# A change to a kernel

A Trainium2 kernel in raw Bass. Each change is traced through the code before it is run; then its result is given, and at the end why.

## The inputs

From the reference program:

~~~python
kernel_name = 'mk_gnn_preln_d4_gnn_r8_87c4cf'
~~~

The reference program's inputs, by name, type and shape:

~~~text
x: float32 [6250, 128]
src: int32 [206250]
dst: int32 [206250]
edge_attr_128: float32 [206250, 128]
edge_attr_2: float32 [206250, 2]
edge_weight: float32 [206250]
L1_gnn_mW1: float32 [258, 128]
L1_gnn_mb1: float32 [128]
L1_gnn_mW2: float32 [128, 128]
L1_gnn_mb2: float32 [128]
L1_gnn_uW1: float32 [256, 128]
L1_gnn_ub1: float32 [128]
L1_gnn_uW2: float32 [128, 128]
L1_gnn_ub2: float32 [128]
L1_gnn_gamma: float32 [128]
L1_gnn_beta: float32 [128]
L2_gnn_weight: float32 [128, 128]
L2_gnn_bias: float32 [128]
L3_gnn_W1: float32 [3, 128, 128]
L3_gnn_b1: float32 [3, 128]
L3_gnn_g1: float32 [3, 128]
L3_gnn_be1: float32 [3, 128]
L3_gnn_W2: float32 [3, 128, 128]
L3_gnn_b2: float32 [3, 128]
L3_gnn_g2: float32 [3, 128]
L3_gnn_be2: float32 [3, 128]
~~~

## The kernel

This version passes the check below. Parts that the changes do not touch are left out, as marked.

~~~python
from contextlib import ExitStack
import concourse.bass as bass
from concourse import mybir
FP32 = mybir.dt.float32
I32 = mybir.dt.int32
ALU = mybir.AluOpType
ACT = mybir.ActivationFunctionType
ENG = mybir.EngineType
NODES = 6250
EDGES = 206250
F = 128
P = 128
BLOCKS = -(-NODES // P)
# ... lines 14 to 16 left out
SG = -(-(TILES + BLOCKS - 1) // P)
TROWS = SG * P
STEPS = TROWS
U = 16
QUAD = 4
# ... lines 22 to 25 left out
PARTS = 3
KA = 2 * PARTS * PARTS
STAGED = 1 + 4 * BODIES
EPS = 1e-5
FAR = 1 << 20
LAYERS = 3
CHUNK = 4
CHUNKS = BLOCKS // CHUNK
C1 = CHUNKS + 1
WN = 2
WCOLS = WN * BLOCKS
WPB = P // WN
WINDOWS = BLOCKS * WPB
WG = -(-WINDOWS // P)
QW = 4
RING = 4
GROUPS = WPB // QW
# ... lines 43 to 49 stand in the diff
RUN = HALF + 1
SUP = 2 * P
SUPS = TROWS * P // SUP
WCH = 5
WGC = WG // WCH
SPECIAL = TROWS
assert WCH * WGC == WG and BODIES * U == STEPS and CHUNKS * CHUNK + 1 == BLOCKS and CHUNKS % 2 == 0 and TROWS >= TILES
def build_gnn(nc, x, rec, dst_rows, ends, sup_ends, attr128, attr2, mW1, mb1, mW2, mb2, uW1, ub1, uW2, ub2, gamma, beta,
              W2g, bias2g, L3W1T, L3b1, L3g1, L3be1, L3W2T, L3b2, L3g2, L3be2, out):
    ctx = ExitStack()
    with ctx:
        def sb(name, shape, dt=FP32):
            return ctx.enter_context(nc.sbuf_tensor(name, shape, dt))
        def sem(name):
            return ctx.enter_context(nc.semaphore(name))
        flag_tab = nc.dram_tensor("flag_tab", (1, 1), I32).ap()
        weight_mat = nc.dram_tensor("weight_mat", (BLOCKS, P, NP), FP32).ap()
        count_mat = nc.dram_tensor("count_mat", (BLOCKS, P, NP), BF16).ap()
        step_tab = nc.dram_tensor("step_tab", (2, AHEAD + TROWS), I32).ap()
        body_tab = nc.dram_tensor("body_tab", (2, BODIES + 1, 32), I32).ap()
# ... lines 70 to 73 left out
        X = sb("X", [P, BLOCKS, F])
        H = sb("H", [P, BLOCKS, F])
        ACC = sb("ACC", [P, BLOCKS, 2 * F + 1])
        T1 = sb("T1", [P, BLOCKS, F])
        BIG = sb("BIG", [P, 2 * NP])
        HT = BIG[:, 0:NP]
        T2 = BIG[:, NP:2 * NP]
        def of_big(at, n):
            return BIG[:, at:at + n], at + n
        G_, at = of_big(0, U * F)
        HE_, at = of_big(at, U * (2 * F + 1))
        DT_, at = of_big(at, 2 * QUAD * P)
        D_, at = of_big(at, U * P)
        RELB_, at = of_big(at, U * P // 2)
        A18_, at = of_big(at, U * P // 2)
        assert at <= 2 * NP
        G = G_.rearrange("p (s f) -> p s f", f=F)
        HE = HE_.rearrange("p (s f) -> p s f", f=2 * F + 1)
        DT = DT_.rearrange("p (s f) -> p s f", f=QUAD * P)
        D = [D_[:, k * P:(k + 1) * P] for k in range(U)]
# ... lines 94 to 97 left out
        REL = REL_WT[:, 0:TROWS]
        WT = REL_WT[:, TROWS:2 * TROWS]
        IDX = sb("IDX", [P, QUADS, QUAD], I32)
        T1f = T1[:, :, :].rearrange("p b f -> p (b f)")
        ACCf = ACC[:, :, :].rearrange("p b f -> p (b f)")
        LO = T1f[:, 0:WINDOWS // 2].bitcast(BF16)
        CODE = T1f[:, WINDOWS // 2:WINDOWS].bitcast(BF16)
        WW = BIG[:, 2 * NP - WINDOWS:2 * NP]
        TD = ACCf[:, 0:WG * SUP]
        RB = ACCf[:, 0:WG * WN * RUN * 3].rearrange("p (g j c r) -> p g j c r", j=WN, c=RUN, r=3)
        TJ = BIG[:, 0:WGC * SUPS].rearrange("p (k c) -> p k c", c=SUPS)
        DLBI = BIG[:, WGC * SUPS:(WGC + 1) * SUPS].bitcast(I32)
        DLB = BIG[:, (WGC + 1) * SUPS:(WGC + 2) * SUPS]
        LOF = BIG[:, 0:WG * P].rearrange("p (g j c) -> p g j c", j=WN, c=HALF)
        CODEF = BIG[:, WG * P:2 * WG * P].rearrange("p (g j c) -> p g j c", j=WN, c=HALF)
        WF = T1f[:, NP - WG * P:NP].rearrange("p (g j c) -> p g j c", j=WN, c=HALF)
        def hots(flat, slots, c):
            return flat.bitcast(BF16).rearrange("p (s k w c) -> p s k w c", s=HSLOTS, k=slots, w=HW)
        OA_, at = of_big(NP, HSLOTS * HW * P // 2)
        OR_, at = of_big(at, HSLOTS * HW * WPAD // 2)
        WST_, at = of_big(at, 2 * (2 + PARTS) * WPB * 2)
        assert at <= 2 * NP - WINDOWS
        OW_ = T1f[:, WINDOWS:WINDOWS + HSLOTS * PARTS * HW * WPAD // 2]
        assert WINDOWS + HSLOTS * PARTS * HW * WPAD // 2 <= NP
        OA, OR, OW = hots(OA_, 1, P), hots(OR_, 1, WPAD), hots(OW_, PARTS, WPAD)
        WST = WST_.bitcast(BF16).rearrange("p (a k w j) -> p a k w j", a=2, k=2 + PARTS, w=WPB)
        RELH0 = WG * WN * RUN * 3
        RELH = ACCf[:, RELH0:RELH0 + TROWS // 2].bitcast(BF16).rearrange("p (g c) -> p g c", c=P)
        AT = T1f[:, NP - SG * 2 * P:NP]
        ATv = AT.rearrange("p (g e c) -> p g e c", e=P, c=2)
        PT = BIG[:, 2 * NP - SG * PARTS * P:2 * NP].bitcast(BF16).rearrange("p (g k e) -> p g k e", k=2 * PARTS, e=P)
        WB = [ACCf[:, k * NP:(k + 1) * NP] for k in range(2)]
        CB = [HT.bitcast(BF16)[:, k * NP:(k + 1) * NP] for k in range(2)]
        WIN = [BIG[:, k * NP:(k + 1) * NP] for k in range(2)]
        HP = BIG[:, 0:3 * NP // 2].bitcast(BF16).rearrange("p (b k f) -> p b k f", k=3, f=F)
        CIN = [BIG[:, 3 * NP // 2:2 * NP].bitcast(BF16), REL_WT[:, 0:NP // 2].bitcast(BF16)]
# ... lines 134 to 136 left out
        iotai = T1[:, 1, :].bitcast(I32)
# ... lines 138 to 142 left out
        wpart = [sb(f"wpart{k}", [P, F], BF16) for k in range(PARTS)]
        wmask = sb("wmask", [P, PARTS + 1])
# ... lines 145 to 158 left out
        w2i = sb("w2i", [P, WG], I32)
        wnode = sb("wnode", [P, WN, WG])
        tw = sb("tw", [P, WG])
        twi = sb("twi", [P, WG], I32)
        wstart = sb("wstart", [P, WN, WG], I32)
        held = sb("held", [P, WN, WG])
        over = sb("over", [P, WG])
        flag = sb("flag", [1, 1], I32)
        WS = sb("WS", [P, 2, WPB])
        iotab = sb("iotab", [P, P], BF16)
        iotab1 = sb("iotab1", [P, P], BF16)
        thr = sb("thr", [P, BLOCKS - 1])
        thrb = sb("thrb", [P, BLOCKS - 1])
        dlasti = sb("dlasti", [P, SG], I32)
        dlast = sb("dlast", [P, SG])
        svec = sb("svec", [P, SG])
        sveci = sb("sveci", [P, SG], I32)
# ... lines 176 to 179 left out
        tsi = sb("tsi", [P, SG], I32)
        bsi = sb("bsi", [P, SG], I32)
        esi = sb("esi", [P, SG], I32)
        es2i = sb("es2i", [P, SG], I32)
        ST = sb("ST", [P, BLOCKS, 6])
        MV = sb("MV", [P, BLOCKS, 2])
        rstd = sb("rstd", [P, BLOCKS])
        nmr = sb("nmr", [P, BLOCKS])
        rcnt = sb("rcnt", [P, BLOCKS])
        cn = sb("cn", [P, BLOCKS])
        RS = BIG[:, 2 * NP - SG * 3 * P:2 * NP].rearrange("p (g c r) -> p g c r", c=P, r=3)
# ... lines 191 to 197 stand in the diff
        dlast_in = sem("dlast_in")
        cmp_ready, tau_ready, steps_ready = sem("cmp_ready"), sem("tau_ready"), sem("steps_ready")
        step_rows_out, regs_in = sem("step_rows_out"), sem("step_regs_in")
        rows_gathered, rel_ready = sem("step_rows_gathered"), sem("rel_rows_ready")
        turned, turn_copied = sem("step_rows_turned"), sem("step_table_copied")
# ... lines 203 to 234 left out
        hot_ready, hot_plain = sem("window_onehots_ready"), sem("window_plain_onehots_ready")
        part_staged = sem("block_weight_part_staged")
        group_ps, group_out, count_out = sem("group_in_psum"), sem("group_weights_copied"), sem("group_counts_copied")
# ... lines 238 to 240 left out
        wsum_ps, wsum_used, csum_ps, osum_ready = sem("dense_sum_ready"), sem("dense_sum_used"), sem("count_sum_ready"), sem("out_sum_ready")
# ... lines 242 to 260 left out
        def pipeline(eng, lag, values, position):
            got = values(0, U)
            for q in range(QUADS):
                position(0, q, got, lambda part, q=q: q >= part)
            with eng.Fori(1, BODIES) as i:
                got = values(i, U)
                for q in range(QUADS):
                    position(i, q, got, lambda part: True)
            if lag:
                got = values(BODIES, lag * QUAD)
                for q in range(lag):
                    position(BODIES, q, got, lambda part, q=q: q < part)
        def wait_alone(eng, signal, value):
            eng.wait_ge(signal, value)
            eng.sem_inc(waits_passed, 1)
# ... lines 276 to 279 left out
        def registers(engine, row, i, top, lag=0, n=U):
            _, values = nc.values_load_multi_w_load_instructions(
                row[bass.ds(i, 1), AHEAD - lag:AHEAD - lag + n], engines=[engine], min_val=0, max_val=top,
                skip_runtime_bounds_check_because="computed on the chip, at most the last block or tile")
# ... lines 284 to 288 left out
        def bank(pair, par, nb):
            return PS[pair + par][:, 0:nb * P]
        def bank3(pair, par, nb):
            return bank(pair, par, nb).rearrange("p (b f) -> p b f", f=F)
# ... lines 293 to 297 left out
        def staggered(eng, stages):
# ... lines 299 to 302 left out
                        body(b - lag, (b - lag) % 2, (b - lag) // 2)
            for b in range(2 * head):
                apart(b)
            with eng.Fori(head, BLOCKS // 2) as i:
                for u in range(2):
                    for lag, body in stages:
                        body(i * 2 + (u - lag), (u - lag) % 2, i + (u - lag) // 2)
            for b in range(BLOCKS - 1, BLOCKS + max(lag for lag, _ in stages)):
                apart(b)
        def again(v):
            return not isinstance(v, int) or v >= 2
        def flag_of(engine, eng):
            eng.wait_ge(flag_out, 16)
            return nc.values_load(flag_tab[0:1, 0:1], engines=[engine], min_val=0, max_val=P * WG)
        def two_ways(eng, overfull, dense, general):
            with eng.If(overfull == 0):
                dense()
            with eng.Else():
# ... lines 321 to 324 left out
        block = ctx.enter_context(nc.Block())
        @block.sync
        def _(sp):
            sp.dma_start(DLBI, sup_ends.broadcast_to([P, SUPS])).then_inc(dlb_in, 16)
            sp.dma_start(dlasti[:, :], ends).then_inc(dlast_in, 16)
            sp.dma_start(X[:, 0:BLOCKS - 1, :], x[0:(BLOCKS - 1) * P, :].rearrange("(b p) f -> p b f", p=P)).then_inc(x_in, 16)
            sp.wait_ge(acc_ready, 1)
            sp.dma_start(X[0:LAST, BLOCKS - 1, :], x[(BLOCKS - 1) * P:NODES, :]).then_inc(x_in, 16)
            for to, of in ((mW1s[:, 0:F], mW1[0:F, :]), (mW1s[:, F:2 * F], mW1[F:2 * F, :]),
                           *((wc[j * 6 + c * 3:j * 6 + c * 3 + 3, :], mW1[2 * F + c:2 * F + c + 1, :].broadcast_to([3, F])) for j in range(PARTS) for c in range(2)),
# ... lines 335 to 339 left out
                if to.tensor is wc:
                    sp.wait_ge(a18_clear, 1)
                sp.dma_start(to, of).then_inc(weights_in, 16)
# ... lines 343 to 349 left out
                sp.dma_start(body_tab[k, 0:BODIES, 0:AHEAD], step_tab[k, 0:STEPS].rearrange("(i u) -> i u", u=U)[:, 0:AHEAD]).then_inc(regs_in, 16)
                sp.dma_start(body_tab[k, 0:BODIES, AHEAD:AHEAD + U], step_tab[k, AHEAD:AHEAD + STEPS].rearrange("(i u) -> i u", u=U)).then_inc(regs_in, 16)
                sp.dma_start(body_tab[k, BODIES:BODIES + 1, 0:AHEAD], step_tab[k:k + 1, STEPS:STEPS + AHEAD]).then_inc(regs_in, 16)
            sp.wait_ge(relh_ready, 1)
            sp.dma_start(rel_tab[0, :].rearrange("(g p c) -> p g c", p=P, c=P), RELH).then_inc(rel_out, 16)
            sp.wait_ge(flag_ready, 1)
# ... lines 356 to 362 stand in the diff
                block_pairs(sp, store_block)
                sp.wait_ge(mat_out[0], 32 * 25)
                sp.wait_ge(mat_out[1], 32 * 24)
            def load_weights(base):
                def body(b, par, i):
# ... lines 368 to 370 left out
            def load_counts(l):
                sp.wait_ge(wsum_used, 2 * BLOCKS + 2)
# ... lines 373 to 386 left out
            two_ways(sp, overfull, store_blocks, lambda: general_table(H, h_ready, C1))
# ... lines 388 to 399 left out
            with sp.Fori(0, LAYERS) as l:
                wait_alone(sp, layer_used, l)
                wait_alone(sp, gelu_done, l * BLOCKS)
                for to, of in ((lw1[:, :], L3W1T[bass.ds(l * F, F), :]), (lw2[:, :], L3W2T[bass.ds(l * F, F), :]),
# ... lines 404 to 407 left out
                    sp.dma_start(to, of).then_inc(layer_in, 16)
                sp.wait_ge(slots_free, STEPS + U)
                sp.wait_ge(h_ready, 4 * C1)
                two_ways(sp, overfull, lambda: load_counts(l), lambda: general_table(H, gelu_done, l * BLOCKS))
            sp.wait_ge(out_ready, 1)
            node_store(sp, out, X, out_stored)
            sp.wait_ge(out_stored, 32)
        @block.gpsimd
        def _(pool):
# ... lines 417 to 425 left out
            pool.iota(w2i[:, :], pattern=[[WN * P, WG]], base=0, channel_multiplier=WN).then_inc(consts, 1)
            def chunk_of(j):
                return range(j * WGC, (j + 1) * WGC)
            for j in range(WCH):
                pool.wait_ge(tw_ready, j + 1)
                for g in chunk_of(j):
                    pool.indirect_dma_start(TD[:, g * SUP:(g + 1) * SUP].bitcast(I32), None, dst_rows, bass.IndirectOffsetOnAxis(ap=twi[:, g:g + 1], axis=0)
# ... lines 433 to 447 left out
            pool.sem_inc(slots_free, U)
            pool.sem_inc(general_slots, SLOTS)
            pool.wait_ge(wcopied, WCOPIES)
            def staged_block(b, par, i):
                at = bass.ds(b * WPB, WPB)
# ... lines 453 to 457 left out
                pool.tensor_copy(WST[:, par, 2, :, :], over4(WW[:, at])).then_inc(part_staged, 1)
                wait_alone(pool, part_staged, b * 5 + 1)
                pool.tensor_tensor(WS[:, 0, :], WW[:, at], first(2), ALU.subtract).then_inc(part_staged, 1)
# ... lines 461 to 467 left out
                pool.sem_inc(ws_ready, 1)
# ... lines 469 to 475 left out
            def gathers(table, at, staged, slots, done):
                stage(0, 0, staged)
                with pool.Fori(0, BODIES) as i:
                    for q in range(QUADS):
                        stage(i * U + (q + 1) * QUAD, (q + 1) % QUADS, staged)
                        pool.wait_ge(staged, at * STAGED + (i * 4 + q + 1))
                        wait_alone(pool, slots, at * STEPS + (i * U + (q + 1) * QUAD))
# ... lines 483 to 486 left out
                wait_alone(pool, staged, (at + 1) * STAGED)
            def general(at):
                wait_alone(pool, general_out, (at + 1) * 32)
                gathers(tables[0], at, general_staged, general_slots, general_gathered)
            nothing = lambda: pool.sem_inc(waits_passed, 1)
# ... lines 492 to 501 left out
            pool.sem_inc(idx_free, 1)
# ... lines 503 to 508 left out
        def _(act):
            for s in copied:
                if s not in (q_sb, agg_sb, o_sb, sup_sb):
                    act.sem_inc(s, 1)
# ... lines 513 to 515 left out
            def relu_norm(n):
                act.wait_ge(norm_ready, n)
                def body(c, nb, par):
                    for j in range(nb):
                        b = c * CHUNK + j
                        last = act.activation(H[:, b, :], X[:, b, :], ACT.Relu, bias=nmr[:, bass.ds(b, 1)], scale=rstd[:, bass.ds(b, 1)])
                    last.then_inc(h_ready, 1)
                chunks(act, body)
            def copy_out(ready, done, to, pair, func=ACT.Copy, base=0, as_blocks=False, **kw):
                def body(c, nb, par):
                    act.wait_ge(ready, base + c + 1)
                    if as_blocks:
                        act.activation(blk(to, c, nb), bank3(pair, par, nb), func, **kw).then_inc(done, 1)
                    else:
                        act.activation(cols(to, c, nb), bank(pair, par, nb), func, **kw).then_inc(done, 1)
# ... lines 531 to 534 left out
            for k in range(3 * SG):
                act.wait_ge(turned, k + 1)
                act.activation((SRC, REL, WT)[k % 3][:, k // 3 * P:(k // 3 + 1) * P], PS[k % 4][:, 0:P], ACT.Copy).then_inc(turn_copied, 1)
            act.activation(RELH, RELF, ACT.Copy).then_inc(relh_ready, 1)
            act.wait_ge(at_gathered, 16 * SG)
            for k in range(PARTS - 1):
                if k:
                    act.wait_ge(at_rest, 2 * k)
                for c in range(2):
                    act.activation(PT[:, :, c * PARTS + k, :], ATv[:, :, :, c], ACT.Copy).then_inc(at_high, 1)
            act.wait_ge(at_rest, 2 * (PARTS - 1))
            for j in range(PARTS):
                act.dma_start(at_tab[:, j * 2 * PARTS:(j + 1) * 2 * PARTS, :].rearrange("(g p) k e -> p g (k e)", p=P),
                              PT.rearrange("p g k e -> p g (k e)")).then_inc(at_out, 16)
            act.wait_ge(at_out, 16 * PARTS)
            act.wait_ge(step_rows_out, 48)
            for k in range(WCOPIES):
# ... lines 552 to 558 stand in the diff
                act.wait_ge(mat_out[par], i * 32)
# ... lines 560 to 569 stand in the diff
                act.wait_ge(mat_out[1], 32 * 24)
            act.wait_ge(rel_out, 16)
            overfull = flag_of(ENG.Activation, act)
            two_ways(act, overfull, copied_blocks, lambda: act.sem_inc(waits_passed, 1))
            stds(2)
            relu_norm(2)
# ... lines 576 to 578 left out
            def stage(col, q):
                act.activation(IDX[:, q, :], SRC[:, bass.ds(col, QUAD)], ACT.Copy).then_inc(staged, 1)
# ... lines 581 to 597 left out
            act.wait_ge(at_out, 16 * PARTS)
# ... lines 599 to 615 left out
            def parts(l):
                def first(c, nb, par):
                    act.activation(HP[:, bass.ds(c * CHUNK, nb), 0, :], blk(H, c, nb), ACT.Copy).then_inc(part1, 1)
                def second(c, nb, par):
                    act.wait_ge(part2, l * C1 + c + 1)
                    act.activation(HP[:, bass.ds(c * CHUNK, nb), 1, :], ACC[:, bass.ds(c * CHUNK, nb), 0:F], ACT.Copy).then_inc(part3, 1)
# ... lines 622 to 625 left out
            with act.Fori(0, LAYERS) as l:
                done = lambda v: l * BLOCKS + (v + 1)
                def turned_sum(v, par, _):
# ... lines 629 to 631 left out
                    act.activation(NB_OT[par], PS[2][:, 0:P], ACT.Copy).then_inc(oT_sb, 1)
# ... lines 633 to 643 left out
                def layer_out(v, par, _):
                    act.wait_ge(yn_ready, done(v))
                    act.activation(H[:, v, :], NB_Y[par], ACT.Gelu).then_inc(gelu_done, 1)
                two_ways(act, overfull, lambda: parts(l), lambda: act.sem_inc(waits_passed, 1))
# ... lines 648 to 650 left out
        def _(pe):
            pe.wait_ge(consts, 5)
            pe.wait_ge(fill_ready, 2)
            for g in range(SG):
                pe.wait_ge(cmp_ready, g + 1)
                mm = pe.matmul(PS[7][:, 0:BLOCKS - 1], ones[:, :], cmp[:, g, :], start=(g == 0), stop=(g == SG - 1))
            mm.then_inc(tau_ready, 1)
# ... lines 658 to 663 left out
            for k in range(WCOPIES):
# ... lines 665 to 668 left out
                for g in range(k // 3 * 4, min(k // 3 * 4 + 4, WG)):
                    of = (LOF, CODEF, WF)[k % 3][:, g, :, :].rearrange("p j c -> p (j c)")
                    mm = pe.transpose(PS[k % 4][:, g % 4 * P:(g % 4 + 1) * P], of, ident[:, :])
                mm.then_inc(wturned, 1)
            pe.wait_ge(over_ready, 1)
            pe.matmul(PS[7][0:1, 0:1], ones[:, 0:1], over[:, 0:1], start=True, stop=True).then_inc(over_ps, 1)
            pe.wait_ge(flag_out, 16)
            pe.wait_ge(wcopied, WCOPIES)
            pe.sem_inc(group_ps, RING)
            def windows(b, par, products):
                for q in range(GROUPS):
                    g, half = q // 2, q % 2
                    pe.wait_ge(hot_ready, (b + 2) * HOTS + g + 1)
                    pe.wait_ge(count_out, b * GROUPS + q + 1)
# ... lines 683 to 700 stand in the diff
                            mm = pe.matmul(PS[2 + par][:, 0:F], WB[par][:, h * P:(h + 1) * P], H[:, h, :], start=(h == 0), stop=(h == BLOCKS - 1))
                        if q == GROUPS - 1:
                            mm.then_inc(wsum_ps, 1)
                assert (GROUPS - lead) * share // 2 == BLOCKS
                return some
            def built_blocks():
                windows(0, 0, lambda q: None)
                with pe.Fori(0, BLOCKS // 2) as i:
                    windows(i * 2 + 1, 1, block_products(i * 2, 0))
                    windows(i * 2 + 2, 0, block_products(i * 2 + 1, 1))
                last = block_products(BLOCKS - 1, 0)
                for q in range(GROUPS):
                    last(q)
            overfull = flag_of(ENG.PE, pe)
            def weight_products(base, array):
                def body(b, par, i):
                    pe.wait_ge(wblk_in[par], (i + 1) * 16)
                    pe.wait_ge(wsum_used, base * BLOCKS + b + 1)
                    for h in range(BLOCKS):
                        mm = pe.matmul(PS[par][:, 0:F], WIN[par][:, h * P:(h + 1) * P], array[:, h, :], start=(h == 0), stop=(h == BLOCKS - 1))
                    mm.then_inc(wsum_ps, 1)
                block_pairs(pe, body)
            def step_sums(at):
                with pe.Fori(0, BODIES) as i:
                    for u in range(U):
                        pe.wait_ge(general_gathered[u % SLOTS], (at * BODIES + i) * 32 + 16 * (u // SLOTS + 1))
                        pe.wait_ge(general_hot, at * STEPS + (i * U + u + 1))
                        pe.matmul(PS[4 + u % 4][:, 0:F], D[u % 4], G[:, u % SLOTS, :], start=True, stop=True).then_inc(general_sum, 1)
            def turn(ready, offset, ps, sb_, array, pair, base=0):
                def body(c, nb, par):
                    pe.wait_ge(ready, c + offset)
                    pe.wait_ge(sb_, base + c)
                    for j in range(nb):
                        mm = pe.transpose(PS[pair + par][:, j * P:(j + 1) * P], array[:, c * CHUNK + j, :], ident[:, :])
                    mm.then_inc(ps, 1)
                chunks_of_pe(body)
            def times(ready, offset, ps, sb_, arrayT, weights, pair, base=0, bias=None):
                def body(c, nb, par):
                    pe.wait_ge(ready, c + offset)
                    pe.wait_ge(sb_, base + c)
                    for j in range(nb):
                        to = PS[pair + par][:, j * P:(j + 1) * P]
                        if bias is not None:
                            pe.matmul(to, ones[0:1, :], bias, start=True, stop=False)
                        mm = pe.matmul(to, arrayT[:, bass.ds((c * CHUNK + j) * P, P)], weights, start=bias is None, stop=True)
                    mm.then_inc(ps, 1)
                chunks_of_pe(body)
            pe.wait_ge(weights_in, 16 * 20)
            pe.sem_inc(wsum_ps, 2)
            pe.wait_ge(h_ready, C1)
            two_ways(pe, overfull, built_blocks, lambda: step_sums(0))
            turn(h_ready, C1 + 1, hT_ps, hT_sb, H, 0)
            def pq(c, nb, par):
# ... lines 754 to 756 left out
                for j in range(nb):
                    lhs = HT[:, bass.ds((c * CHUNK + j) * P, P)]
                    pe.matmul(PS[2 + par][:, j * P:(j + 1) * P], lhs, mW1s[:, 0:F], start=True, stop=True)
                    mm = pe.matmul(PS[4 + par][:, j * P:(j + 1) * P], lhs, mW1s[:, F:2 * F], start=True, stop=True)
                mm.then_inc(p_ps, 1)
# ... lines 762 to 764 left out
            def pe_quad(i, q, b, on):
                if on(0):
# ... lines 767 to 771 left out
                    for u in range(QUAD):
                        to = PS[q % 2][:, u * F:(u + 1) * F]
                        pe.matmul(to, DT[:, q % 2, u * P:(u + 1) * P], T1[:, b[q * QUAD + u], :], start=True, stop=False)
                        pe.matmul(to, A18[:, q, u * P:(u + 1) * P], w18[:, :], start=False, stop=False)
                        mm = pe.matmul(to, ident[:, :], G[:, q * QUAD + u, :], start=False, stop=True)
                    mm.then_inc(pre_ps, 1)
# ... lines 778 to 802 left out
            with pe.Fori(0, LAYERS) as l:
                done = lambda v: l * BLOCKS + (v + 1)
                def products(b, par, i):
# ... lines 806 to 808 left out
                    for h in range(BLOCKS):
                        mm = pe.matmul(PS[par][:, 0:3 * F], CIN[par][:, h * P:(h + 1) * P], HP[:, h, :, :].rearrange("p k f -> p (k f)"),
                                       start=(h == 0), stop=(h == BLOCKS - 1))
                    mm.then_inc(csum_ps, 1)
# ... lines 813 to 844 left out
        def _(dve):
            links = [0]
            def link(ins):
                ins.then_inc(link_done, 1)
                links[0] += 1
                dve.wait_ge(link_done, links[0])
            for s in (q_sb, agg_sb, o_sb, sup_sb):
                dve.sem_inc(s, 1)
# ... lines 853 to 869 left out
            def rstds(n):
# ... lines 871 to 873 left out
                dve.scalar_tensor_tensor(nmr[:, :], MV[:, :, 0], -1.0, rstd[:, :], ALU.mult, ALU.mult).then_inc(norm_ready, 1)
            dve.memset(wc[:, :], 0.0).then_inc(a18_clear, 1)
            link(dve.memset(X[:, BLOCKS - 1, :], 0.0))
            dve.sem_inc(acc_ready, 1)
# ... lines 878 to 889 left out
            for k in range(WCH):
                for n in range(WGC):
                    g = k * WGC + n
                    last = dve.tensor_scalar(TJ[:, n, :], DLB, wnode[:, 0, g:g + 1], None, ALU.is_lt, ALU.add, accum_out=tw[:, g:g + 1])
                link(last)
                dve.tensor_copy(chunk(twi, k), chunk(tw, k)).then_inc(tw_ready, 1)
            dve.wait_ge(dlast_in, 16)
            link(dve.tensor_copy(dlast[:, :], dlasti[:, :]))
# ... lines 898 to 900 left out
            link(dve.scalar_tensor_tensor(thr[:, :], iota[:, 0:BLOCKS - 1], 1.0, PS[7][:, 0:BLOCKS - 1], ALU.add, ALU.add))
            for g in range(SG):
                last = dve.tensor_scalar(cmp[:, g, :], thr[:, :], svec[:, g:g + 1], None, ALU.is_le, ALU.add, accum_out=bs[:, g:g + 1])
            link(last)
            link(dve.tensor_tensor(ts[:, :], svec[:, :], bs[:, :], ALU.subtract))
            dve.tensor_scalar(es[:, :], ts[:, :], float(P), float(EDGES - P), ALU.mult, ALU.min)
            link(dve.tensor_scalar(b128[:, :], ts[:, :], float(TILES - 1), float(SPECIAL - TILES + 1), ALU.is_equal, ALU.mult))
            link(dve.tensor_tensor(b128[:, :], b128[:, :], ts[:, :], ALU.add))
            link(dve.tensor_copy(tsi[:, :], b128[:, :]))
            dve.tensor_scalar(b128[:, :], bs[:, :], float(P), None, ALU.mult)
            link(dve.tensor_copy(bsi[:, :], bs[:, :]))
            link(dve.tensor_copy(esi[:, :], es[:, :]))
            dve.tensor_scalar(es2i[:, :], es[:, :], 2.0, None, ALU.mult).then_inc(steps_ready, 1)
            for k in range(WCH):
                dve.wait_ge(chunk_in[k], 16 * WGC)
                for n in range(WGC):
                    g = k * WGC + n
                    tile = TD[:, g * SUP:(g + 1) * SUP]
                    last = dve.tensor_scalar(tile, tile.bitcast(I32), wnode[:, 0, g:g + 1], None, ALU.is_lt, ALU.add, accum_out=over[:, g:g + 1])
                link(last)
                link(dve.scalar_tensor_tensor(chunk(tw, k), chunk(tw, k), float(SUP), chunk(over, k), ALU.mult, ALU.add))
                dve.tensor_copy(chunk(wstart[:, 0, :], k), chunk(tw, k)).then_inc(wstart_ready, 1)
            dve.sem_inc(td_counted, 1)
            dve.wait_ge(x_in, 32)
            statistics(X, 1)
            rstds(1)
            for g in range(SG):
                dve.wait_ge(rows_gathered, 16 * SG)
                dve.tensor_copy(SRCF[:, g, :], RS[:, g, :, 0].bitcast(I32)).then_inc(rel_ready, 1)
                dve.tensor_scalar(RELF[:, g, :], RS[:, g, :, 1].bitcast(I32), b128[:, g:g + 1], None, ALU.subtract).then_inc(rel_ready, 1)
            dve.wait_ge(weights_in, 16 * 20)
            for j in range(PARTS):
                link(dve.tensor_scalar(wmask[:, j:j + 1], svec[:, 0:1], float(j * 2 * PARTS), None, ALU.is_ge))
                link(dve.tensor_scalar(wmask[:, PARTS:PARTS + 1], svec[:, 0:1], float((j + 1) * 2 * PARTS), None, ALU.is_lt))
                link(dve.tensor_tensor(wmask[:, j:j + 1], wmask[:, j:j + 1], wmask[:, PARTS:PARTS + 1], ALU.mult))
            for j in range(PARTS):
                link(dve.tensor_copy(wpart[j][:, :], wc[:, :]))
                link(dve.tensor_tensor(wc[:, :], wc[:, :], wpart[j][:, :], ALU.subtract))
            link(dve.tensor_scalar(wc[:, :], wpart[0][:, :], wmask[:, 0:1], None, ALU.mult))
            link(dve.scalar_tensor_tensor(wc[:, :], wpart[1][:, :], wmask[:, 1:2], wc[:, :], ALU.mult, ALU.add))
            link(dve.scalar_tensor_tensor(w18[:, :], wpart[2][:, :], wmask[:, 2:3], wc[:, :], ALU.mult, ALU.add))
            for k in range(PARTS - 1):
                dve.wait_ge(at_high, 2 * (k + 1))
                for c in range(2):
                    to = PT[:, :, c * PARTS + PARTS - 1, :] if k else ATv[:, :, :, c]
                    dve.tensor_tensor(to, ATv[:, :, :, c], PT[:, :, c * PARTS + k, :], ALU.subtract).then_inc(at_rest, 1)
            dve.wait_ge(turned, 3 * SG)
            dve.wait_ge(relh_ready, 1)
            for j in range(WN):
                for k in range(WCH):
                    dve.wait_ge(chunk_in[k], 16 * WGC * (j + 2))
                    for g in range(k * WGC, (k + 1) * WGC):
                        own = RB[:, g, j, :, 1]
                        last = dve.tensor_scalar(own, own.bitcast(I32), wnode[:, j, g:g + 1], None, ALU.is_equal, ALU.add, accum_out=held[:, j, g:g + 1])
                    link(last)
                    if j + 1 < WN:
                        link(dve.tensor_tensor(chunk(tw, k), chunk(tw, k), chunk(held[:, j, :], k), ALU.add))
                        dve.tensor_copy(chunk(wstart[:, j + 1, :], k), chunk(tw, k)).then_inc(wstart_ready, 1)
                    part = slice(k * WGC, (k + 1) * WGC)
# ... lines 960 to 969 stand in the diff
                                   accum_out=over[:, 0:1]))
            dve.sem_inc(over_ready, 1)
            dve.wait_ge(over_ps, 1)
            dve.tensor_copy(flag[:, :], PS[7][0:1, 0:1]).then_inc(flag_ready, 1)
            dve.wait_ge(wcopied, WCOPIES)
            def across(row, n):
                return row[:, 0:n].rearrange("p (a c j) -> p a c j", a=1, j=4).broadcast_to([P, HW, n // 4, 4])
            def along(par, k, g, n):
                return WST[:, par, k, g * HW:(g + 1) * HW, :].rearrange("p w (a j) -> p w a j", a=1).broadcast_to([P, HW, n // 4, 4])
            def four(to):
                return to.rearrange("p w (c j) -> p w c j", j=4)
            def added(b, par):
                dve.wait_ge(wsum_ps, b + 3)
                dve.tensor_tensor(X[:, b, :], X[:, b, :], PS[2 + par][:, 0:F], ALU.add).then_inc(wsum_used, 1)
            def onehots(b, par, late):
                wait_alone(dve, ws_ready, b + 1)
                for g in range(HOTS):
                    k = g % HSLOTS
                    if late and g == HOTS // 2:
                        added(b - 2, par)
                    dve.wait_ge(group_ps, b * GROUPS + (2 * g + RING - 2))
                    dve.tensor_tensor(four(OR[:, k, 0, :, :]), across(iotab1, WPAD), along(par, 1, g, WPAD), ALU.is_equal).then_inc(hot_plain, 1)
                    dve.tensor_tensor(four(OA[:, k, 0, :, :]), across(iotab, P), along(par, 0, g, P), ALU.is_equal)
                    dve.wait_ge(hot_plain, b * HOTS + g + 1)
                    for part in range(PARTS):
                        last = dve.tensor_tensor(four(OW[:, k, part, :, :]), four(OR[:, k, 0, :, :]), along(par, 2 + part, g, WPAD), ALU.mult)
                    last.then_inc(hot_ready, 1)
            def built_blocks():
                onehots(0, 0, False)
                onehots(1, 1, False)
                with dve.Fori(1, BLOCKS // 2) as i:
                    onehots(i * 2, 0, True)
                    onehots(i * 2 + 1, 1, True)
                onehots(BLOCKS - 1, 0, True)
                added(BLOCKS - 2, 1)
                added(BLOCKS - 1, 0)
                dve.wait_ge(wsum_used, BLOCKS + 2)
            dve.sem_inc(hot_ready, 2 * HOTS)
            overfull = flag_of(ENG.DVE, dve)
            def weight_sums(base, array):
                def body(b, par, i):
                    dve.wait_ge(wsum_ps, base * BLOCKS + b + 3)
                    dve.tensor_tensor(array[:, b, :], array[:, b, :], PS[par][:, 0:F], ALU.add).then_inc(wsum_used, 1)
                block_pairs(dve, body)
                dve.wait_ge(wsum_used, (base + 1) * BLOCKS + 2)
            def rest_parts(l):
                def rest1(c, nb, par):
                    dve.wait_ge(part1, l * C1 + c + 1)
                    dve.tensor_tensor(ACC[:, bass.ds(c * CHUNK, nb), 0:F], blk(H, c, nb), HP[:, bass.ds(c * CHUNK, nb), 0, :], ALU.subtract).then_inc(part2, 1)
# ... lines 1019 to 1024 left out
            def onehot(i, u, weighted, slots=4, signal=general_hot):
                col = bass.ds(i * U + u, 1)
                return dve.tensor_scalar(D[u % slots], iota[:, :], REL[:, col], WT[:, col] if weighted else None,
                                         ALU.is_equal, ALU.mult if weighted else ALU.bypass).then_inc(signal, 1)
            def accumulate(i, u, at, to, width, sums, slots):
                dve.wait_ge(sums, at * STEPS + (i * U + u + 1))
                dve.wait_ge(slots, at * STEPS + (i * U + u + SLOTS))
                dve.tensor_tensor(to, to, PS[4 + u % 4][:, 0:width], ALU.add).then_inc(slots, 1)
            def pass_sums(at, array, weighted):
                with dve.Fori(0, BODIES) as i:
                    b = registers(ENG.DVE, blk_row, i, BLOCKS - 1)
                    for u in range(U + 2):
                        if u < U:
                            onehot(i, u, weighted)
                        if u >= 2:
                            accumulate(i, u - 2, at, array[:, b[u - 2], :], F, general_sum, general_slots)
                wait_alone(dve, general_slots, (at + 1) * STEPS + SLOTS)
            dve.wait_ge(h_ready, C1)
            two_ways(dve, overfull, built_blocks, lambda: pass_sums(0, X, True))
            statistics(X, 2)
            rstds(2)
            def q_out(c, nb, par):
                dve.wait_ge(p_ps, c + 1)
                for j in range(nb):
                    last = dve.tensor_tensor(T1[:, c * CHUNK + j, :], PS[4 + par][:, j * P:(j + 1) * P], bc["mb1"][:, :], ALU.add)
                last.then_inc(q_sb, 1)
# ... lines 1051 to 1054 left out
            dve.wait_ge(at_out, 16 * PARTS)
            link(dve.memset(ACC[:, :, :], 0.0))
            dve.sem_inc(acc_ready, 1)
            def dve_quad(i, q, b, on):
                def step_onehot(u):
                    if on(0):
                        last = dve.tensor_scalar(D[q * QUAD + u], iota[:, :], REL[:, bass.ds(i * U + q * QUAD + u, 1)], None, ALU.is_equal)
                        if u == QUAD - 1:
                            last.then_inc(onehot_ready, 1)
                def step_sum(u):
                    if on(2):
                        to = ACC[:, b[q * QUAD + u], :]
                        dve.wait_ge(sum_ready, i * U + ((q - 2) * QUAD + u + 1))
                        dve.wait_ge(slots_free, i * U + ((q - 2) * QUAD + u + U))
                        dve.tensor_tensor(to, to, PS[4 + u][:, 0:2 * F + 1], ALU.add).then_inc(slots_free, 1)
                if on(0):
# ... lines 1071 to 1073 left out
                    dve.tensor_scalar(DT[:, q % 2, :], RELB[:, q, :], svec[:, 0:1], None, ALU.is_equal).then_inc(dt_ready, 1)
# ... lines 1075 to 1087 left out
            def mean_hidden(c, nb, par):
                for j in range(nb):
                    b = c * CHUNK + j
                    last = dve.tensor_scalar(ACC[:, b, 0:F], ACC[:, b, 0:F], rcnt[:, bass.ds(b, 1)], None, ALU.mult)
                last.then_inc(s_ready, 1)
            chunks(dve, mean_hidden)
            def agg_out(c, nb, par):
                dve.wait_ge(agg_ps, c + 1)
                for j in range(nb):
                    b = c * CHUNK + j
                    last = dve.scalar_tensor_tensor(ACC[:, b, 0:F], bc["mb2"][:, :], cn[:, bass.ds(b, 1)], PS[2 + par][:, j * P:(j + 1) * P], ALU.mult, ALU.add)
                last.then_inc(agg_sb, 1)
            chunks(dve, agg_out)
            wide = lambda n, nb: bc[n][:, :].rearrange("p (a f) -> p a f", a=1).broadcast_to([P, nb, F])
            def residual(c, nb, par):
                dve.tensor_tensor(blk(H, c, nb), blk(H, c, nb), wide("ub2", nb), ALU.add).then_inc(s_ready, 1)
# ... lines 1104 to 1106 left out
            def upd_out(c, nb, par):
                dve.wait_ge(o_ps, c + 1)
                dve.tensor_tensor(blk(T1, c, nb), bank3(0, par, nb), blk(H, c, nb), ALU.add).then_inc(o_sb, 1)
# ... lines 1110 to 1113 left out
            def normed(n, to, signal, base):
                wait_alone(dve, norm_ready, n)
                def body(c, nb, par):
                    for j in range(nb):
                        b = c * CHUNK + j
                        last = dve.tensor_scalar(to[:, b, :], to[:, b, :], MV[:, b, 0:1], rstd[:, bass.ds(b, 1)], ALU.subtract, ALU.mult)
                    last.then_inc(signal, 1)
                chunks(dve, body)
            def times_plus(array, scale, shift, plus, signal_a, a0, signal_b):
                def one(c, nb, par):
                    dve.tensor_tensor(blk(array, c, nb), blk(array, c, nb), wide(scale, nb), ALU.mult).then_inc(signal_a, 1)
                def two(c, nb, par):
                    dve.wait_ge(signal_a, a0 + c + 1)
                    dve.tensor_tensor(blk(array, c, nb), blk(array, c, nb), wide(shift, nb) if plus is None else blk(plus, c, nb),
                                      ALU.add).then_inc(signal_b, 1)
# ... lines 1129 to 1133 left out
            def add_to_x(c, nb, par):
                dve.wait_ge(o_sb, c + C1 + 2)
                dve.tensor_tensor(blk(X, c, nb), blk(X, c, nb), blk(T1, c, nb), ALU.add).then_inc(s_ready, 1)
# ... lines 1137 to 1144 left out
            def bias_init(c, nb, par):
                dve.tensor_copy(blk(H, c, nb), wide("bias2g", nb)).then_inc(s_ready, 1)
# ... lines 1147 to 1150 left out
            def relu_to_x(c, nb, par):
                dve.scalar_tensor_tensor(blk(X, c, nb), blk(H, c, nb), 0.0, blk(X, c, nb), ALU.max, ALU.add).then_inc(s_ready, 1)
# ... lines 1153 to 1157 left out
            with dve.Fori(0, LAYERS) as l:
# ... lines 1159 to 1161 left out
                def out_sum(v, par, _):
                    if again(v):
                        dve.wait_ge(oT_ps, done(v - 2))
                    dve.tensor_tensor(NB_O[par], H[:, v, :], ACC[:, v, F:2 * F], ALU.add).then_inc(csum_part, 1)
                    dve.wait_ge(csum_ps, done(v))
                    for n, k in enumerate((2, 1, 0)):
                        dve.wait_ge(csum_part, (l * BLOCKS + v) * 3 + (n + 1))
                        dve.tensor_tensor(NB_O[par], NB_O[par], PS[par][:, k * F:(k + 1) * F], ALU.add).then_inc(osum_ready if k == 0 else csum_part, 1)
# ... lines 1170 to 1183 left out
                def shift_h(v, par, _):
                    if again(v):
                        dve.wait_ge(yn_ready, done(v - 2))
                    dve.tensor_tensor(NB_S[par], H[:, v, :], bc["be2"][:, :], ALU.add).then_inc(h_shifted, 1)
                def norm_z(v, par, _):
# ... lines 1189 to 1193 left out
                    dve.tensor_scalar(NB_Z[par], PS[4 + par][:, 0:F], MV[:, par, 0:1], rstd[:, par:par + 1], ALU.subtract, ALU.mult).then_inc(zn_ready, 1)
                def norm_y(v, par, _):
# ... lines 1196 to 1200 left out
                    dve.tensor_scalar(NB_Y[par], PS[6 + par][:, 0:F], MV[:, 2 + par, 0:1], rstd[:, 2 + par:3 + par], ALU.subtract, ALU.mult).then_inc(y_normed, 1)
                    dve.wait_ge(y_normed, done(v))
                    dve.tensor_tensor(NB_Y[par], NB_Y[par], bc["g2"][:, :], ALU.mult).then_inc(y_scaled, 1)
                    dve.wait_ge(y_scaled, done(v))
                    dve.wait_ge(h_shifted, done(v))
                    dve.tensor_tensor(NB_Y[par], NB_Y[par], NB_S[par], ALU.add).then_inc(yn_ready, 1)
# ... lines 1207 to 1211 left out
                def general():
                    def out_init(c, nb, par):
                        dve.tensor_tensor(blk(T1, c, nb), blk(H, c, nb), ACC[:, bass.ds(c * CHUNK, nb), F:2 * F], ALU.add).then_inc(agg_sb, 1)
# ... lines 1215 to 1219 left out
                dve.sem_inc(layer_used, 1)
            dve.wait_ge(gelu_done, LAYERS * BLOCKS)
            def final(c, nb, par):
                dve.tensor_tensor(blk(X, c, nb), blk(X, c, nb), blk(H, c, nb), ALU.add).then_inc(s_ready, 1)
            chunks(dve, final)
            dve.wait_ge(s_ready, 8 * C1)
            dve.sem_inc(out_ready, 1)
# ... lines 1227 to 1257 left out
~~~

## The check

Each version is built for the chip and then run in the instruction-level simulator with its race detector on. The run must end, and the outputs must be finite and agree with the reference within bounds. A version can fail by a data race, a semaphore race, a deadlock, NaN or inf, wrong values, a read of memory that it has not written, or a refusal by the build. The simulator fills memory that was never written with NaN and refuses most reads of bytes that still belong to an earlier tile.

## Change 1, to the kernel above

~~~diff
--- before.py
+++ after.py
@@ -43,7 +43,8 @@
 HW = 8
 HOTS = WPB // HW
 HSLOTS = 2
-WPAD = 4 * -(-WCOLS // 4)
+WPAD = 4 * -(-BLOCKS // 4)
+HCOLS = QW * BLOCKS
 BF16 = mybir.dt.bfloat16
 NP = BLOCKS * P
 HALF = P // WN
@@ -191,7 +192,8 @@
         RELF = BIG[:, 0:SG * P].rearrange("p (g c) -> p g c", c=P)
         SRCF = BIG[:, SG * P:2 * SG * P].rearrange("p (g c) -> p g c", c=P)
         cmp = T2[:, 2 * SG * P:2 * SG * P + SG * (BLOCKS - 1)].rearrange("p (g b) -> p g b", b=BLOCKS - 1)
-        PS = [ctx.enter_context(nc.psum_tensor(f"ps{k}", [P, 512], FP32)) for k in range(8)]
+        PP = [ctx.enter_context(nc.psum_tensor(f"ps{k}", [P, 2, 512], FP32)) for k in range(4)]
+        PS = [PP[k // 2][:, k % 2, :] for k in range(8)]
         waits_passed = sem("waits_passed")
         fill_ready, consts, ident_zero = sem("fill_ready"), sem("consts"), sem("ident_zero")
         x_in, weights_in, layer_in = sem("x_in"), sem("weights_in"), sem("layer_weights_in")
@@ -356,7 +358,7 @@
             sp.dma_start(flag_tab, flag[:, :]).then_inc(flag_out, 16)
             overfull = flag_of(ENG.SP, sp)
             def store_block(b, par, i):
-                sp.wait_ge(group_out, (b + 1) * GROUPS + 4)
+                sp.wait_ge(group_out, (b + 1) * GROUPS + 2)
                 sp.dma_start(weight_mat[b, :, :], WB[par]).then_inc(mat_out[par], 16)
                 sp.dma_start(count_mat[b, :, :], CB[par]).then_inc(mat_out[par], 16)
             def store_blocks():
@@ -552,7 +554,7 @@
                 which, n = k % 3, min(4 * P, WINDOWS - k // 3 * 4 * P)
                 act.wait_ge(wturned, k + 1)
                 act.activation((LO, CODE, WW)[which][:, k // 3 * 4 * P:k // 3 * 4 * P + n], PS[k % 4][:, 0:n], ACT.Copy).then_inc(wcopied, 1)
-            act.sem_inc(group_out, 4)
+            act.sem_inc(group_out, 2)
             act.sem_inc(count_out, 2)
             act.sem_inc(wsum_used, 2)
             def group_copies(b, par, i):
@@ -560,10 +562,11 @@
                 act.wait_ge(wsum_ps, b + 1)
                 for q in range(GROUPS):
                     act.wait_ge(group_ps, b * GROUPS + q + 1 + RING)
-                    for pair, to, done in ((q % 2, CB[par], count_out), (4 + q % 4, WB[par], group_out)):
+                    for pair, to, done in ((0, CB[par], count_out), (2 + q % 2, WB[par], group_out)):
+                        side = 0 if pair else q % 2 * HCOLS
                         act.activation(
                             to.rearrange("p (h d) -> p h d", d=P)[:, :, q * QW * WN:(q + 1) * QW * WN].rearrange("p h (w j) -> p h w j", j=WN),
-                            PS[pair][:, 0:QW * WCOLS].rearrange("p (w h j) -> p h w j", w=QW, j=WN), ACT.Copy).then_inc(done, 1)
+                            PP[pair][:, :, side:side + HCOLS].rearrange("p j (w h) -> p h w j", w=QW), ACT.Copy).then_inc(done, 1)
             def copied_blocks():
                 block_pairs(act, group_copies)
                 act.wait_ge(mat_out[0], 32 * 25)
@@ -683,18 +686,20 @@
                     pe.wait_ge(group_out, b * GROUPS + q + 1)
                     for j in range(QW):
                         w = half * QW + j
-                        one = OA[:, g % HSLOTS, 0, w, :]
-                        pe.matmul(PS[q % 2][:, j * WCOLS:(j + 1) * WCOLS], one, OR[:, g % HSLOTS, 0, w, 0:WCOLS], start=True, stop=True)
-                        for k in range(PARTS):
-                            mm = pe.matmul(PS[4 + q % 4][:, j * WCOLS:(j + 1) * WCOLS], one, OW[:, g % HSLOTS, k, w, 0:WCOLS],
-                                           start=(k == 0), stop=(k == PARTS - 1))
+                        for k in range(1 + PARTS):
+                            for half in range(WN):
+                                rows = slice(half * HALF, (half + 1) * HALF)
+                                hot = OW[rows, g % HSLOTS, k - 1, w, 0:BLOCKS] if k else OR[rows, g % HSLOTS, 0, w, 0:BLOCKS]
+                                pair, side = (2 + q % 2, 0) if k else (0, q % 2 * HCOLS)
+                                to = PP[pair][:, half, side + j * BLOCKS:side + (j + 1) * BLOCKS]
+                                mm = pe.matmul(to, OA[rows, g % HSLOTS, 0, w, :], hot, start=(k < 2), stop=(k in (0, PARTS)), tile_position=(half * HALF, 0))
                     mm.then_inc(group_ps, 1)
                     products(q)
             def block_products(b, par):
                 lead, share = 2, 7
                 def some(q):
                     if q == lead:
-                        pe.wait_ge(group_out, (b + 1) * GROUPS + 4)
+                        pe.wait_ge(group_out, (b + 1) * GROUPS + 2)
                         pe.wait_ge(wsum_used, b + 1)
                     if q >= lead:
                         for h in range((q - lead) * share // 2, (q - lead + 1) * share // 2):
@@ -960,10 +965,10 @@
                     number = RB[:, part, j, 0:HALF, 0].bitcast(I32)
                     low, code = LOF[:, part, j, :], CODEF[:, part, j, :]
                     dve.tensor_scalar(low.bitcast(I32), number, P - 1, None, ALU.bitwise_and)
-                    link(dve.tensor_scalar(code.bitcast(I32), number, 7, 1, ALU.logical_shift_right, ALU.logical_shift_left))
+                    link(dve.tensor_scalar(code.bitcast(I32), number, 7, None, ALU.logical_shift_right))
                     dve.tensor_copy(low, low.bitcast(I32))
                     dve.tensor_copy(WF[:, part, j, :], RB[:, part, j, 0:HALF, 2])
-                    last = dve.scalar_tensor_tensor(code, code.bitcast(I32), float(j + 1), RB[:, part, j, 0:HALF, 1], ALU.add, ALU.mult)
+                    last = dve.scalar_tensor_tensor(code, code.bitcast(I32), 1.0, RB[:, part, j, 0:HALF, 1], ALU.add, ALU.mult)
                     if j == WN - 1:
                         last.then_inc(wcode_ready, 1)
             link(dve.tensor_scalar(held[:, :, :].rearrange("p j g -> p (j g)"), held[:, :, :].rearrange("p j g -> p (j g)"), HALF + 0.5, None, ALU.is_gt, ALU.add,
~~~

### Trace

1. Hunks in order.
- Constants: `WPAD` goes from 100 to 4*13 = 52, and `HCOLS` = 4*49 = 196 is new. `WPAD` sizes OR and OW.
- PSUM: eight one-bank tensors become four [P, 2, 512] tensors PP, with PS[k] a view of PP[k // 2].
- `store_block`: the group_out wait drops from +4 to +2.
- ACT: the group_out seed goes from 4 to 2. `group_copies` reads two banks of PP per copy, counts from PP[0] and weights from PP[2 + q % 2].
- PE `windows`: each window is split into two 64-row halves by the `rows` slices, with `tile_position` to match, one bank per half. `block_products` waits with +2.
- DVE: the code becomes (number >> 7) + 1 in place of 2*(number >> 7) + j + 1.

2. Sizes: do the views still fit? One PP tensor is 2*512*4 = 4096 bytes, two banks, and four of them fill the 16 KiB. PS[0..7] are banks 0..7 if allocation is in order. OR and OW shrink, so `assert at <= 2 * NP - WINDOWS` and the OW assert get easier. `across` takes 52 columns as 13 x 4, and `four` takes 52 as 13 x 4. The columns read are 0:49, all written. Sizes close.

3. Code meaning: does column h still say which block? The one-hot compares with iotab1 over 52 columns. The lines that fill iotab1 are left out, but the old code j + 1 for column j of block 0 implies column + 1. The new code is h + 1 for a real entry and 0 where the mask is 0, so column h matches. j is no longer in the code and must come from the row. CODEF is laid out `(g j c)` with c = HALF, and PE transposes `p (j c)`, so partitions 0..63 carry j = 0 and 64..127 carry j = 1. The new `rows` slice selects exactly that. Largest code: 48 + 1 = 49, exact in bf16. The integer shift keeps one scalar with None for the second, as the bitwise_and line beside it does; float(1.0) is added in fp32. The layout agrees.

4. Copy addresses: source `PP[pair][:, :, side:side + HCOLS]` viewed "p j (w h) -> p h w j" has h step 1 (49), w step 49 (4), j step 512 (2). Destination is h step 128, w step 2, j step 1. For q = 1, w = 2, j = 1, h = 3, destination column is 3*128 + 8 + 5 = 397; source is bank j = 1, column side + 2*49 + 3. Consistent. The Trainium skill, "Advanced Engine Details and Errata", says one instruction may read several PSUM banks. Count side is 0 or 196, end 392 <= 512; weight side is 0, end 196. Bounds hold.

5. Row tiles: can two tiles write one bank at once? Half 0 always writes the even bank of its pair (0, 4 or 6), half 1 the odd one (1, 5 or 7). Row tile 0 and row tile 64 never share a bank. Operands OA[rows] and the hot slice start at partition 0 or 64, equal to the row position; the output starts at 0, equal to the column position. M = 128, N = 49, bf16 inputs, fp32 out. Legal on what is printed.

6. Accumulation flags: for one j, k = 0 is start and stop in bank 0 or 1. k = 1 starts in the weight pair, k = 2 adds, k = 3 adds and stops. A start clears the bits of the whole bank, but window j's parts are finished before window j + 1 starts there. Banks 0 and 1 hold single-matmul results only. The sums survive.

7. Semaphores for slot reuse. Weights: before group q of block 0, PE waits group_out >= q + 1 with seed 2, so q - 1 copies are done, groups 0..q-2. Group q reuses pair 2 + q % 2, last used by q - 2. First trips: q = 0 and 1 pass on the seed, q = 2 waits for 3, one copy. Last, q = 15 waits for 16, fourteen copies, 0..13. Store and products of block b wait for (b+1)*16 + 2, which is every copy of blocks 0..b. Counts: same with count_out. No deadlock, since ACT's copy of q waits group_ps q + 5 = seed 4 + q + 1.

8. Does the packing of counts put two engines in one bank? Group q + 1 of counts needs only groups 0..q-1 copied, so PE may write columns 196..391 of banks 0 and 1 while ACT reads columns 0..195 for q. Bytes are disjoint, banks and quadrants are the same, and nothing orders them. The Trainium skill, "PSUM — Partial Sum Buffer", calls this a collision even at disjoint columns. Before, `PS[q % 2]` kept them apart. So a real hazard on the chip; whether a run meets it depends on timing, and whether the detector works by bank rather than by byte is not shown. It stays open as a possible B.

9. Loop variables in `windows`: which window does each matmul take? At the top of q, `g, half = q // 2, q % 2`. Inside, `w = half * QW + j` is evaluated for every j, and beneath it `for half in range(WN)` rebinds the same name. By hand for q = 0: j = 0 has half = 0, so w = 0. The inner loop ends with half = 1. j = 1 then gives w = 5, j = 2 gives w = 6, j = 3 gives w = 7. For q = 1: half = 1, w = 4, 5, 6, 7, right. So every even group writes windows 5, 6, 7 in place of 1, 2, 3. Is `half` reset inside the j loop? No printed line does so.

10. Consequence: the group q = 0 copy puts j = 1..3 into destination columns (w, j) of windows 1, 2, 3 of the block, with the edges of windows 5, 6, 7. Three windows of eight carry another node's weights and counts, six of every sixteen nodes. All reads stay inside the ready slot g % 2, since hot_ready covers all eight windows, so no fault of bounds or unwritten data hides it. The matrices feed X through `added` and, through count_mat, all three layers. Values are finite. This holds on every schedule if the built_blocks path runs (overfull == 0), which the design plainly expects.

11. Weighing: the rebound `half` is certain and gives wrong, finite sums. The shared count banks are a possible conflict that could be reported earlier, if the detector counts banks. The code formula, copies and slot counts hold. The forecast is wrong values, with a bank conflict as the second candidate.

Verdict before the run: it gives wrong values (chance of passing: 3 in 100).

### Result

The version failed with a data race.

~~~text
PsumBankConflict: PSUM bank conflict (core 0): Activation READ(ps0) and the earlier PE WRITE(ps0) both use PSUM bank 0, partitions 0-31, and nothing orders them: the earlier instruction is PE instruction #185 and engine Activation is only synchronized with PE instructions through #160.
Prior Instruction I-3446 :  PE Matmult out=[dt.float32@ps0_set+343:[[1024, 128], [1, 49]]] in=[dt.bfloat16@BIG_set+14956:[[25088, 64], [1, 49]], dt.bfloat16@BIG_set+13440:[[25088, 64], [1, 128]]] start_tensor_calc=True stop_tensor_calc=True tile_size=(64, 128) tile_position=(0, 0) 
Current Instruction I-1713 : ACT Activation wait:S[group_in_psum]>=R[Activation_tmp_1710] out=[dt.bfloat16@BIG_set:[[25088, 128], [128, 49], [1, 8]]] in=[dt.float32@ps0_set:[[1024, 128], [1, 49], [49, 4], [512, 2]], 0, 1, 0] func=ActivationFunctionType.Copy  update:S[group_counts_copied]++1
~~~

## Trying a fix

Step 8 found this race. The message's `ps0` is PP[0]: the PE write at offset 343 is count column 196 + 3*49, the last window of an odd group, in bank 0, while ACT reads the even group at columns 0:196 there. A repair needs separate bank pairs per parity: PP[2 + q % 2] has room beside the weights, and both existing waits guard it. Step 9's rebound `half` must be cured too.

~~~diff
--- before.py
+++ after.py
@@ -563,9 +563,8 @@
                 for q in range(GROUPS):
                     act.wait_ge(group_ps, b * GROUPS + q + 1 + RING)
-                    for pair, to, done in ((0, CB[par], count_out), (2 + q % 2, WB[par], group_out)):
-                        side = 0 if pair else q % 2 * HCOLS
+                    for side, to, done in ((HCOLS, CB[par], count_out), (0, WB[par], group_out)):
                         act.activation(
                             to.rearrange("p (h d) -> p h d", d=P)[:, :, q * QW * WN:(q + 1) * QW * WN].rearrange("p h (w j) -> p h w j", j=WN),
-                            PP[pair][:, :, side:side + HCOLS].rearrange("p j (w h) -> p h w j", w=QW), ACT.Copy).then_inc(done, 1)
+                            PP[2 + q % 2][:, :, side:side + HCOLS].rearrange("p j (w h) -> p h w j", w=QW), ACT.Copy).then_inc(done, 1)
             def copied_blocks():
                 block_pairs(act, group_copies)
@@ -688,10 +687,10 @@
                         w = half * QW + j
                         for k in range(1 + PARTS):
-                            for half in range(WN):
-                                rows = slice(half * HALF, (half + 1) * HALF)
+                            for r in range(WN):
+                                rows = slice(r * HALF, (r + 1) * HALF)
                                 hot = OW[rows, g % HSLOTS, k - 1, w, 0:BLOCKS] if k else OR[rows, g % HSLOTS, 0, w, 0:BLOCKS]
-                                pair, side = (2 + q % 2, 0) if k else (0, q % 2 * HCOLS)
-                                to = PP[pair][:, half, side + j * BLOCKS:side + (j + 1) * BLOCKS]
-                                mm = pe.matmul(to, OA[rows, g % HSLOTS, 0, w, :], hot, start=(k < 2), stop=(k in (0, PARTS)), tile_position=(half * HALF, 0))
+                                side = 0 if k else HCOLS
+                                to = PP[2 + q % 2][:, r, side + j * BLOCKS:side + (j + 1) * BLOCKS]
+                                mm = pe.matmul(to, OA[rows, g % HSLOTS, 0, w, :], hot, start=(k < 2), stop=(k in (0, PARTS)), tile_position=(r * HALF, 0))
                     mm.then_inc(group_ps, 1)
                     products(q)
~~~

Before group q, PE's waits on `count_out` and `group_out` cover both copies of group q - 2, the last readers of its bank pair; ACT may read q - 1 only in the other pair. Columns end at 392 of 512. The new risk is a start flag beside finished results: the count matmul stops before the weight start, and clearing bits leaves data. With `r`, `w` takes all eight windows. A left-out line that clashes later is the remaining doubt. Chance of passing: 85 in 100.

The patched version passed the check.

The pass confirms that moving counts beside the weights in `PP[2 + q % 2]` and renaming the inner index to `r` work together; the patched version was not run on a chip. The wrong values of step 9 were never shown by a run. Separate bank pairs were not the only repair, as the sentence before the patch has it: a `count_out` seed of 1 in place of 2 would make group q wait for the count copy of group q - 1, at the price of that overlap; this was not run. The patch cures the race with both waits unchanged, so it adds no order; it gives up `PP[0]` as separate space for counts, leaving banks 0 and 1 unused by the groups.

## Why change 1 failed

The deciding rule is in the message and in the Trainium skill's page "PSUM — Partial Sum Buffer": a TensorE write against a ScalarE read on one bank and quadrant collides even at disjoint columns. Before the change `PS[q % 2]` put neighbouring groups' counts in different banks, so a seed of 2 was enough. The page measured errors and wrong reads, so a chip is exposed whenever the two overlap.

The trace in hindsight. Step 8 described this exact pair but left it open, because "whether the detector works by bank rather than by byte is not shown". The check's description does not list a bank conflict, but the page that step 8 cites already made the pair a fault, and the message shows that the detector works by bank and partitions. Step 8 also said that meeting it depends on timing. The message judges missing order, "nothing orders them", which the seed of 2 settles for group 1 before any run.

Step 7 closed "Counts: same with count_out". That holds for the bytes of each side, but for whole banks group q + 1 needed copy q finished, and the wait did not ask for it.

Step 11 then ranked the conflict below the loop fault, though it arises in the first two groups, before any values can be compared.

Steps 9 and 10 stand from the code: `for half in range(WN)` rebinds the name used in `w = half * QW + j`. Its wrong values were not run to a comparison. The patched version loops with `for r in range(WN)` and lacks that fault.

To carry over. When a change packs two generations of a buffer into different columns of one PSUM bank, recount the reuse waits per bank and quadrant: disjoint columns do not separate the accesses of two engines, such as a TensorE write and a ScalarE read.
